# A change to a kernel

A Trainium2 kernel in Tile. Each change is traced through the code before it is run; then its result is given, and at the end why.

## The inputs

From the reference program:

~~~python
kernel_name = 'mk_xattn_ffn_d2_seqx_r4_0d2c97'
~~~

The reference program's inputs, by name, type and shape:

~~~text
x: float32 [4, 512, 256]
ctx_768: float32 [4, 1601, 192]
mask_BxS_bf1: bool [4, 512]
mask_BxS2_bf1: bool [4, 1601]
L0_xattn_Wq: float32 [256, 256]
L0_xattn_bq: float32 [256]
L0_xattn_Wk: float32 [192, 256]
L0_xattn_bk: float32 [256]
L0_xattn_Wv: float32 [192, 256]
L0_xattn_bv: float32 [256]
L0_xattn_Wo: float32 [256, 256]
L0_xattn_bo: float32 [256]
L0_ffn_Wg: float32 [256, 8]
L0_ffn_W11: float32 [8, 256, 512]
L0_ffn_W12: float32 [8, 256, 512]
L0_ffn_W2: float32 [8, 512, 256]
L1_xattn_Wq: float32 [256, 128]
L1_xattn_Wk: float32 [192, 128]
L1_xattn_Wv: float32 [192, 256]
L1_xattn_W_film_in: float32 [256, 512]
L1_xattn_b_film_in: float32 [512]
L1_xattn_W_film_out: float32 [256, 512]
L1_xattn_b_film_out: float32 [512]
L1_xattn_g_norm_in: float32 [256]
L1_xattn_b_norm_in: float32 [256]
L1_xattn_g_norm_out: float32 [256]
L1_xattn_b_norm_out: float32 [256]
L1_xattn_g_ffn: float32 [256]
L1_xattn_b_ffn: float32 [256]
L1_xattn_W1: float32 [256, 1024]
L1_xattn_b1: float32 [1024]
L1_xattn_W2: float32 [1024, 256]
L1_xattn_b2: float32 [256]
L1_xattn_log_dt: float32 [256]
L1_xattn_A_re: float32 [256, 64]
L1_xattn_A_im: float32 [256, 64]
L1_xattn_C_re: float32 [256, 64]
L1_xattn_C_im: float32 [256, 64]
L1_xattn_D_skip: float32 [256]
L1_xattn_mod_gate: float32 []
L1_ffn_Wq: float32 [16, 64, 256]
L1_ffn_Wk: float32 [16, 64, 256]
L1_ffn_Wv: float32 [8, 64, 256]
L1_ffn_Ws: float32 [16, 8, 256]
L1_ffn_Wd: float32 [16, 8, 256]
L1_ffn_Wo: float32 [8, 256, 64]
~~~

## The kernel

This version passes the check below. Parts that the changes do not touch are left out, as marked.

~~~python
import math
from contextlib import ExitStack
import numpy as np
import concourse.bass as bass
import concourse.tile as tile
from concourse import mybir
from concourse.masks import make_identity
from concourse._compat import with_exitstack
F32 = mybir.dt.float32
I32 = mybir.dt.int32
U8 = mybir.dt.uint8
AF = mybir.ActivationFunctionType
ALU = mybir.AluOpType
AX = mybir.AxisListType
PSUM = bass.MemoryType.PSUM
P = 128
B, S, C = 4, 512, 256
NT = B * S // P
QT = S // P
G, CKV = 1601, 192
NG = (G + P - 1) // P
GL = G - (NG - 1) * P
NKV = [(n * 512, min(512, G - n * 512)) for n in range((G + 511) // 512)]
EPS = 1e-5
AH, AD, AG = 16, 16, 4
CLAMP = 10000.0
FE, FI = 8, 512
XH, XD, TOPK = 4, 32, 32
XSCALE = 1.0 / math.sqrt(XD)
BIG = float(2.0**100)
TAKEN = -3.0e38
HID = 4 * C
NS = 64
SH, SD, SE = 16, 64, 8
TWO_PI = 2.0 * math.pi
PI_IN = 3.1415925
MAGIC = 12582912.0
# ... lines 38 to 40 left out
def load_attention(nc, a, wp, ident):
    w = {}
    w["wq"] = wp.tile([P, 2, 512], F32, name="wq")
    nc.sync.dma_start(w["wq"], a["a_wq"].rearrange("(k p) m -> p k m", p=P))
    w["bq"] = wp.tile([P, AG], F32, name="bq")
    nc.sync.dma_start(w["bq"], a["a_bq"])
    for n, width in (("wk", 512), ("wv", C)):
        w[n + "0"] = wp.tile([P, width], F32, name=n + "0", tag=n + "0")
        nc.sync.dma_start(w[n + "0"], a["a_" + n][0:P, :])
        w[n + "1"] = wp.tile([CKV - P + 1, width], F32, name=n + "1", tag=n + "1")
        nc.sync.dma_start(w[n + "1"], a["a_" + n][P:, :])
    w["wo"] = wp.tile([P, AG, C], F32, name="wo")
    nc.sync.dma_start(w["wo"], a["a_wo"].rearrange("(k p) m -> p k m", p=P))
    return w
def load_context(nc, a, pool, b):
    c0 = pool.tile([P, G], F32, name="c0", tag="c0")
    nc.sync.dma_start(c0, a["ctxT"][b, 0:P, :])
    c1 = pool.tile([CKV - P + 1, G], F32, name="c1", tag="c1")
    nc.sync.dma_start(c1[: CKV - P], a["ctxT"][b, P:CKV, :])
    nc.gpsimd.memset(c1[CKV - P :], 1.0)
    return c0, c1
def attend(nc, tc, a, xr, ident, ones, evac, normalized, flag):
    NU = 26
    LEAD = 34
    with ExitStack() as st:
        wp = st.enter_context(tc.tile_pool(name="a_w", bufs=1))
        p1 = st.enter_context(tc.tile_pool(name="a_1", bufs=1))
        p2 = st.enter_context(tc.tile_pool(name="a_2", bufs=2))
        p3 = st.enter_context(tc.tile_pool(name="a_3", bufs=3))
        ps_s = st.enter_context(tc.tile_pool(name="a_s", bufs=3, space=PSUM))
        ps_t = st.enter_context(tc.tile_pool(name="a_t", bufs=3, space=PSUM))
        ps_a = st.enter_context(tc.tile_pool(name="a_a", bufs=1, space=PSUM))
        ps_p = st.enter_context(tc.tile_pool(name="a_p", bufs=1, space=PSUM))
# ... lines 74 to 76 left out
        spread = wp.tile([4, P], F32, name="spread")
# ... lines 78 to 80 left out
        nms = [p1.tile([P, QT, P], F32, name=f"nm{i}", tag=f"nm{i}") for i in range(2)]
        for t in nms:
            nc.gpsimd.memset(t, 0.0)
        mx = p1.tile([P, B * AG, QT, 4, 4], F32, name="mx")
        sums = p1.tile([P, B * AG, 16], F32, name="sums")
        acc = ps_a.tile([P, S], F32, name="acc")
        nc.vector.memset(acc, 0.0)
        xnT, vs, kTs, qTs, qms, oNs, ous = {}, {}, {}, {}, {}, {}, {}
        def queries_in(b):
            xn = normalized([xr[b * QT + i] for i in range(QT)])
            xnT[b] = p2.tile([P, 2, S], F32, name="xnT", tag="xnT")
            for k in range(2):
                tp = ps_p.tile([P, QT, P], F32, name="tp", tag="pj")
                for i, s in enumerate(xn):
                    nc.tensor.transpose(tp[:, i, :], s[:, k * P : (k + 1) * P], ident)
                evac(xnT[b][:, k, :], tp.rearrange("p a b -> p (a b)"))
        def values(b, c):
            c0, c1 = ctx_sb[b]
            if c == 0:
                vs[b] = p2.tile([P, NG, AH, AD + 1], F32, name="v", tag="v")
                nc.gpsimd.memset(vs[b][:, :, :, AD : AD + 1], 1.0)
            v = vs[b]
            pv = ps_p.tile([P, 2, C], F32, name="pv", tag="pj")
            for i in range(min(2, NG - c)):
                wd = P if c + i < NG - 1 else GL
                cols = slice((c + i) * P, (c + i) * P + wd)
                nc.tensor.matmul(pv[:wd, i, :], c0[:, cols], w["wv0"], start=True, stop=False)
                nc.tensor.matmul(pv[:wd, i, :], c1[:, cols], w["wv1"], start=False, stop=True)
            if c + 1 < NG:
                evac(v[:, c : c + 2, :, 0:AD], pv.rearrange("p c (h d) -> p c h d", d=AD))
            else:
                evac(v[:GL, c, :, 0:AD], pv[:GL, 0, :].rearrange("p (h d) -> p h d", d=AD))
        def keys(gi, n):
            b, g = divmod(gi, AG)
            c0, c1 = ctx_sb[b]
            if n == 0:
                kTs[gi] = p3.tile([P, G], F32, name="kT", tag="kT")
            o, wd = NKV[n]
            cols = slice(g * P, (g + 1) * P)
            pk = ps_p.tile([P, 512], F32, name="pk", tag="pj")
            nc.tensor.matmul(pk[:, :wd], w["wk0"][:, cols], c0[:, o : o + wd], start=True, stop=False)
            nc.tensor.matmul(pk[:, :wd], w["wk1"][:, cols], c1[:, o : o + wd], start=False, stop=True)
            evac(kTs[gi][:, o : o + wd], pk[:, :wd])
        def queries(gi):
            b, g = divmod(gi, AG)
            pq = ps_p.tile([P, S], F32, name="pq", tag="pj")
            for k in range(2):
                nc.tensor.matmul(
                    pq, w["wq"][:, k, g * P : (g + 1) * P], xnT[b][:, k, :], start=(k == 0), stop=(k == 1)
                )
            qTs[gi] = p3.tile([P, S], F32, name="qT", tag="qT")
            nc.vector.tensor_scalar(qTs[gi], pq, w["bq"][:, g : g + 1], AD**-0.5, ALU.add, ALU.mult)
        def projections(gi):
            b, g = divmod(gi, AG)
            todo = []
            if g == 0:
                todo.append(lambda: queries_in(b))
            todo.append(lambda: queries(gi))
            todo += [lambda n=n: keys(gi, n) for n in range(len(NKV))]
            todo += [lambda c=c: values(b, c) for c in range(0, NG, 2) if g == min(1, c // 6)]
            return todo
        def maxima_mm(gi, u, pair):
            for j in (2 * pair, 2 * pair + 1):
                rows = slice(32 * j, 32 * j + AD)
                pss = ps_s.tile([P, 512], F32, name="pss", tag="pss")
                if u < 12:
                    qt, n = divmod(u, 3)
                    o, wd = NKV[n]
                    nc.tensor.matmul(
                        pss[:, :wd], qTs[gi][rows, qt * P : (qt + 1) * P], kTs[gi][rows, o : o + wd],
                        start=True, stop=True,
                    )
                    nc.vector.tensor_reduce(mx[:, gi, qt, j, n : n + 1], pss[:, :wd], AX.X, ALU.max)
                else:
                    o, wd = NKV[3]
                    for qt in range(QT):
                        nc.tensor.matmul(
                            pss[:, qt * wd : (qt + 1) * wd], qTs[gi][rows, qt * P : (qt + 1) * P],
                            kTs[gi][rows, o : o + wd], start=True, stop=True,
                        )
                    nc.vector.tensor_reduce(
                        mx[:, gi, :, j, 3], pss[:, : QT * wd].rearrange("p (q w) -> p q w", q=QT), AX.X, ALU.max
                    )
                yield
        def row_max(gi):
            nc.vector.tensor_reduce(
                nms[gi % 2].rearrange("p q (j r) -> p q j r", r=32)[:, :, :, AD], mx[:, gi], AX.X, ALU.max, negate=True
            )
        def shifted(gi):
            tp = ps_p.tile([P, QT, P], F32, name="tp", tag="pj")
            for qt in range(QT):
                nc.tensor.transpose(tp[:, qt, :], nms[gi % 2][:, qt, :], ident)
            qms[gi] = p2.tile([P, S], F32, name="qm", tag="qm")
            nc.vector.tensor_tensor(qms[gi], tp.rearrange("p a b -> p (a b)"), qTs[gi], ALU.add)
        def weights_mm(gi, c, pair, pT):
            wd = P if c < NG - 1 else GL
            for j in (2 * pair, 2 * pair + 1):
                rows = slice(32 * j, 32 * j + AD + 1)
                pst = ps_t.tile([P, S], F32, name="pst", tag="pst")
                nc.tensor.matmul(
                    pst[:wd, :], kTs[gi][rows, c * P : c * P + wd], qms[gi][rows, :], start=True, stop=True
                )
                nc.scalar.activation(pT[:wd, j, :], pst[:wd, :], AF.Exp)
                yield
        def gather(gi, c, pT):
            b, g = divmod(gi, AG)
            wd = P if c < NG - 1 else GL
            for j in range(4):
                nc.tensor.matmul(
                    acc[32 * j : 32 * j + AD + 1, :], vs[b][:wd, c, AG * g + j, :], pT[:wd, j, :],
                    start=(c == 0), stop=(c == NG - 1), tile_position=(0, 32 * j),
                )
        def taken(gi):
            ou = p2.tile([P, S], F32, name="ou", tag="ou")
            nc.scalar.copy(ou, acc)
            nc.sync.dma_start(sums[:, gi, :], ou.rearrange("(j r) q -> j r q", r=32)[:, AD, :])
            rs = p2.tile([P, 16], F32, name="rs", tag="rs")
            nc.vector.reciprocal(rs, sums[:, gi, :])
            r4 = p2.tile([4, S], F32, name="r4", tag="r4")
            nc.sync.dma_start(r4, rs)
            ous[gi] = (ou, r4)
        def scaled(gi):
            b, g = divmod(gi, AG)
            ou, r4 = ous.pop(gi)
            if g == 0:
                oNs[b] = p2.tile([P, AG, S], F32, name="oN", tag="oN")
            bc = ps_p.tile([P, S], F32, name="bc", tag="pj")
            nc.tensor.matmul(bc, spread, r4, start=True, stop=True)
            nc.vector.tensor_tensor(oNs[b][:, g, :], bc, ou, ALU.mult)
        def output(b, qt):
            po = ps_p.tile([P, C], F32, name="po", tag="pj")
            for g in range(AG):
                nc.tensor.matmul(
                    po, oNs[b][:, g, qt * P : (qt + 1) * P], w["wo"][:, g, :], start=(g == 0), stop=(g == AG - 1)
                )
            nc.vector.tensor_tensor(xr[b * QT + qt], po, xr[b * QT + qt], ALU.add)
        def s_unit(s):
            gi, i = divmod(s, NU)
            return maxima_mm(gi, i // 2, 1 - i % 2) if gi < B * AG else iter(())
        for f in projections(0) + projections(1):
            f()
        todo = []
        for s in range(0, LEAD, 2):
            x, y = s_unit(s), s_unit(s + 1)
            for _ in range(2):
                next(x), next(y)
            if s + 2 == NU:
                row_max(0)
            if s + 2 == NU + 4:
                shifted(0)
        late = {}
        def at(t, f):
            late.setdefault(t, []).append(f)
        pTs = {}
        n_slots = B * AG * NU
        for t in range(n_slots + 26):
            gi, i = divmod(t, NU)
            c, pair = divmod(i, 2)
            if i == 2 and gi + 2 < B * AG:
                if gi % AG == 0 and gi // AG + 1 < B:
                    ctx_sb[gi // AG + 1] = load_context(nc, a, p2, gi // AG + 1)
                todo += projections(gi + 2)
            if gi < B * AG:
                if pair == 0:
                    pTs[gi, c] = p3.tile([P, 4, S], F32, name="pT", tag="pT")
                x, y = weights_mm(gi, c, pair, pTs[gi, c]), s_unit(t + LEAD)
                for _ in range(2):
                    next(x), next(y, None)
            s = t + LEAD + 1
            if s % NU == 0 and s // NU <= B * AG:
                done = s // NU - 1
                row_max(done)
                at(t + 4, lambda done=done: shifted(done))
            if pair == 0 and t >= 4:
                g2, i2 = divmod(t - 4, NU)
                if g2 < B * AG:
                    gather(g2, i2 // 2, pTs.pop((g2, i2 // 2)))
                    if i2 // 2 == NG - 1:
                        taken(g2)
                        at(t + 11, lambda g2=g2: scaled(g2))
                        if g2 % AG == AG - 1:
                            for qt in range(QT):
                                at(t + 13 + 2 * qt, lambda b=g2 // AG, qt=qt: output(b, qt))
            for f in late.pop(t, ()):
                f()
            if todo and pair == 1:
                todo.pop(0)()
        assert not todo and not late
        m = p1.tile([P, B * AG * QT * 4], F32, name="m")
        nc.vector.tensor_reduce(m, mx.rearrange("p g q j n -> p (g q j) n"), AX.X, ALU.max)
        low = p1.tile([P, B * AG * QT * 4], F32, name="low")
        nc.vector.tensor_scalar(low, m, CLAMP, None, ALU.is_le)
        cnt = p1.tile([P, 2], F32, name="cnt")
        nc.vector.scalar_tensor_tensor(low, m, 104.0 - CLAMP, low, ALU.is_ge, ALU.mult, accum_out=cnt[:, 0:1])
        one = p1.tile([P, B * AG * 16], F32, name="one")
        nc.vector.tensor_scalar(one, sums.rearrange("p g c -> p (g c)"), 0.5, None, ALU.is_ge)
        nc.vector.tensor_reduce(cnt[:, 1:2], one, AX.X, ALU.add)
        pn = ps_p.tile([P, 2], F32, name="pn", tag="pj")
# ... lines 279 to 281 left out
def attend_any(nc, tc, a, xr, ident, ones, evac, normalized, to_channels):
    with ExitStack() as st:
        wp = st.enter_context(tc.tile_pool(name="g_w", bufs=1))
        p1 = st.enter_context(tc.tile_pool(name="g_1", bufs=1))
        p2 = st.enter_context(tc.tile_pool(name="g_2", bufs=2))
        ps_2 = st.enter_context(tc.tile_pool(name="g_p2", bufs=2, space=PSUM))
        ps_1 = st.enter_context(tc.tile_pool(name="g_p1", bufs=1, space=PSUM))
# ... lines 289 to 291 left out
        even = wp.tile([P, 2], F32, name="even")
        nc.gpsimd.memset(even, 1.0 / G)
        pick = wp.tile([P, 4, P], F32, name="pick")
        for j in range(4):
            nc.vector.tensor_copy(pick[:, j, :], ident[:, 32 * j + AD : 32 * j + AD + 1].to_broadcast([P, P]))
        spread = wp.tile([P, P], F32, name="spread")
# ... lines 298 to 301 left out
        oN = [p1.tile([P, AG, S], F32, name=f"oN{b}", tag=f"oN{b}") for b in range(B)]
        uni = p1.tile([P, B, AG], F32, name="uni")
        nans = p1.tile([P, B * AG, QT * 4 * len(NKV)], F32, name="nans")
        nm = p1.tile([P, QT, P], F32, name="nm")
        nc.gpsimd.memset(nm, 0.0)
        acc = ps_1.tile([P, S], F32, name="acc")
        nc.vector.memset(acc, 0.0)
        ua = ps_1.tile([P, 2], F32, name="ua")
        nc.vector.memset(ua, 0.0)
        for b in range(B):
            c0, c1 = load_context(nc, a, p1, b)
            xnT = p1.tile([P, 2, S], F32, name="xnT", tag="xnT")
            to_channels(xnT, normalized([xr[b * QT + i] for i in range(QT)]), ps_2, "pj")
            v = p1.tile([P, NG, AH, AD + 1], F32, name="v", tag="v")
            nc.gpsimd.memset(v[:, :, :, AD : AD + 1], 1.0)
            for c in range(NG):
                wd = P if c < NG - 1 else GL
                cols = slice(c * P, c * P + wd)
                pv = ps_2.tile([P, C], F32, name="pv", tag="pj")
# ... lines 321 to 323 left out
            for g in range(AG):
                gi = b * AG + g
                cols = slice(g * P, (g + 1) * P)
                kT = p2.tile([P, G], F32, name="kT", tag="kT")
                for o, wd in NKV:
                    pk = ps_2.tile([P, 512], F32, name="pk", tag="pj")
# ... lines 330 to 332 left out
                pq = ps_2.tile([P, S], F32, name="pq", tag="pj")
                for k in range(2):
                    nc.tensor.matmul(pq, w["wq"][:, k, cols], xnT[:, k, :], start=(k == 0), stop=(k == 1))
                qT = p2.tile([P, S], F32, name="qT", tag="qT")
                nc.vector.tensor_scalar(qT, pq, w["bq"][:, g : g + 1], AD**-0.5, ALU.add, ALU.mult)
                mx = p2.tile([P, QT, 4, 4], F32, name="mx", tag="mx")
                for qt in range(QT):
                    for j in range(4):
                        rows = slice(32 * j, 32 * j + AD)
                        for n, (o, wd) in enumerate(NKV):
                            pss = ps_2.tile([P, 512], F32, name="pss", tag="pss")
# ... lines 344 to 346 left out
                            sc = p2.tile([P, 512], F32, name="sc", tag="sc")
                            nc.vector.tensor_copy(sc[:, :wd], pss[:, :wd])
                            nc.vector.tensor_reduce(mx[:, qt, j, n : n + 1], sc[:, :wd], AX.X, ALU.max)
                            junk = p2.tile([P, 512], F32, name="junk", tag="junk")
# ... lines 351 to 355 left out
                neg = p2.tile([P, QT, 4], F32, name="neg", tag="neg")
# ... lines 357 to 360 left out
                tp = ps_2.tile([P, QT, P], F32, name="tp", tag="pj")
                for qt in range(QT):
                    nc.tensor.transpose(tp[:, qt, :], nm[:, qt, :], ident)
                nmT = p2.tile([P, S], F32, name="nmT", tag="nmT")
                nc.vector.tensor_copy(nmT, tp.rearrange("p a b -> p (a b)"))
                shift = p1.tile([P, 4, S], F32, name="shift", tag="shift")
                for j in range(4):
                    pb = ps_2.tile([P, S], F32, name="pb", tag="pj")
                    nc.tensor.matmul(pb, pick[:, j, :], nmT, start=True, stop=True)
                    nc.vector.tensor_copy(shift[:, j, :], pb)
                for c in range(NG):
                    wd = P if c < NG - 1 else GL
                    pT = p2.tile([P, 4, S], F32, name="pT", tag="pT")
                    for j in range(4):
                        rows = slice(32 * j, 32 * j + AD)
                        pst = ps_2.tile([P, S], F32, name="pst", tag="pss")
# ... lines 377 to 392 left out
                ou = p2.tile([P, S], F32, name="ou", tag="ou")
                nc.scalar.copy(ou, acc)
                pb = ps_2.tile([P, S], F32, name="pb", tag="pj")
# ... lines 396 to 398 left out
        nan1 = p1.tile([P, 1], F32, name="nan1")
        nc.vector.tensor_reduce(nan1, nans.rearrange("p g c -> p (g c)"), AX.X, ALU.add)
        pn = ps_2.tile([P, 1], F32, name="pn", tag="pj")
        nc.tensor.matmul(pn, ones, nan1, start=True, stop=True)
        anynan = p1.tile([P, 1], I32, name="anynan")
        nc.vector.tensor_scalar(anynan, pn, 0.5, None, ALU.is_gt)
        for b in range(B):
# ... lines 406 to 408 left out
            for qt in range(QT):
                po = ps_2.tile([P, C], F32, name="po", tag="pj")
# ... lines 411 to 416 left out
def kernel_body(ctx: ExitStack, tc: tile.TileContext, a: dict, out: bass.AP):
    nc = tc.nc
    const = ctx.enter_context(tc.tile_pool(name="const", bufs=1))
    small = ctx.enter_context(tc.tile_pool(name="small", bufs=3))
    lnp = ctx.enter_context(tc.tile_pool(name="lnp", bufs=5))
    ident = const.tile([P, P], F32, name="ident")
    make_identity(nc, ident)
    ones = const.tile([P, P], F32, name="ones")
    nc.gpsimd.memset(ones, 1.0)
    nhalf = const.tile([P, 4], F32, name="nhalf")
    nc.gpsimd.memset(nhalf, -0.5)
    rev_i = const.tile([P, 8], I32, name="rev_i")
    nc.gpsimd.iota(rev_i, pattern=[[-1, 8]], base=8, channel_multiplier=0)
    rev = const.tile([P, 8], F32, name="rev")
    nc.vector.tensor_copy(rev, rev_i)
    xr = []
    for t in range(NT):
        x_t = const.tile([P, C], F32, name=f"xr{t}", tag=f"xr{t}")
# ... lines 435 to 437 left out
    def evac(dst, src):
        flip[0] ^= 1
        if flip[0]:
            nc.scalar.copy(dst, src)
        else:
            nc.vector.tensor_copy(dst, src)
    def ln_stats(srcs):
        n = len(srcs)
        st = small.tile([P, 4, 6], F32, name="ln_st", tag="ln_st")
        mv = small.tile([P, 4, 2], F32, name="ln_mv", tag="ln_mv")
        for i, s in enumerate(srcs):
            nc.vector.bn_stats(st[:, i, :], s)
            nc.vector.bn_aggr(mv[:, i, :], st[:, i, :])
        ve = small.tile([P, 4], F32, name="ln_ve", tag="ln_ve")
        nc.vector.tensor_scalar(ve[:, :n], mv[:, :n, 1], EPS, None, ALU.add)
        rs = small.tile([P, 4], F32, name="ln_rs", tag="ln_rs")
        nc.gpsimd.tensor_tensor(rs[:, :n], ve[:, :n], nhalf[:, :n], ALU.pow)
        return mv, rs
    def normalize(dsts, srcs):
        mv, rs = ln_stats(srcs)
        for i, (d, s) in enumerate(zip(dsts, srcs)):
            nc.vector.tensor_scalar(d, s, mv[:, i, 0:1], rs[:, i : i + 1], ALU.subtract, ALU.mult)
    def normalized(srcs):
        got = [lnp.tile([P, C], F32, name="ln_x", tag="ln_x") for _ in srcs]
        normalize(got, srcs)
        return got
    def to_channels(dst, srcs, psum, tag):
        for k in range(2):
            tp = psum.tile([P, 4, P], F32, name="tp", tag=tag)
            for i, s in enumerate(srcs):
                nc.tensor.transpose(tp[:, i, :], s[:, k * P : (k + 1) * P], ident)
            evac(dst[:, k, :], tp.rearrange("p a b -> p (a b)"))
    def top2_mask(pool, src, n, tag):
        def wide(v):
            return v.unsqueeze(2).to_broadcast([P, n, 8])
        rev_w = rev.unsqueeze(1).to_broadcast([P, n, 8])
        mask = pool.tile([P, n, 8], F32, name=f"{tag}_mask", tag=f"{tag}_mask")
        cur = src
        for k in range(2):
            top = pool.tile([P, n], F32, name=f"{tag}_top", tag=f"{tag}_top")
            nc.vector.tensor_reduce(top, cur, AX.X, ALU.max)
            t = pool.tile([P, n, 8], F32, name=f"{tag}_t", tag=f"{tag}_t")
            nc.vector.tensor_tensor(t, cur, wide(top), ALU.is_equal)
            nc.vector.tensor_tensor(t, t, rev_w, ALU.mult)
            first = pool.tile([P, n], F32, name=f"{tag}_first", tag=f"{tag}_first")
            nc.vector.tensor_reduce(first, t, AX.X, ALU.max)
            if k == 0:
                nc.vector.tensor_tensor(mask, t, wide(first), ALU.is_equal)
                rest = pool.tile([P, n, 8], F32, name=f"{tag}_rest", tag=f"{tag}_rest")
# ... lines 487 to 492 left out
    flag = const.tile([1, 1], I32, name="flag")
# ... lines 494 to 498 left out
    keep = mid.enter_context(tc.tile_pool(name="keep", bufs=1))
    kT4 = keep.tile([P, 4, C], F32, name="kT4")
    with ExitStack() as st:
        p1 = st.enter_context(tc.tile_pool(name="f_1", bufs=1))
        p2 = st.enter_context(tc.tile_pool(name="f_2", bufs=2))
        p3 = st.enter_context(tc.tile_pool(name="f_3", bufs=3))
        ps_h = st.enter_context(tc.tile_pool(name="f_h", bufs=2, space=PSUM))
        ps_1 = st.enter_context(tc.tile_pool(name="f_ps", bufs=1, space=PSUM))
        def load_expert(e):
            w11 = p2.tile([P, 2, FI], F32, name="w11", tag="w11")
            nc.sync.dma_start(w11, a["f_w11"][e].rearrange("(k p) i -> p k i", p=P))
            w12 = p2.tile([P, 2, FI], F32, name="w12", tag="w12")
            nc.sync.dma_start(w12, a["f_w12"][e].rearrange("(k p) i -> p k i", p=P))
            w2 = p2.tile([P, 4, C], F32, name="w2", tag="w2")
            nc.sync.dma_start(w2, a["f_w2"][e].rearrange("(k p) o -> p k o", p=P))
            return w11, w12, w2
        wg = p1.tile([P, 2, FE], F32, name="wg")
        nc.sync.dma_start(wg, a["f_wg"].rearrange("(k p) e -> p k e", p=P))
        xnT = [p1.tile([P, 2, S], F32, name=f"fx{b}", tag=f"fx{b}") for b in range(B)]
        pg = ps_1.tile([P, NT, FE], F32, name="pg", tag="pg")
# ... lines 519 to 526 left out
        sm = p1.tile([P, NT, FE], F32, name="sm")
        gm = p1.tile([P, NT], F32, name="gm")
        def wide(v):
            return v.unsqueeze(2).to_broadcast([P, NT, FE])
# ... lines 531 to 543 left out
        def s4_tile(name):
            return p1.tile([P, C], F32, name=name, tag=name)
        def twice(name, src):
            t = s4_tile(name)
            nc.gpsimd.dma_start(t[0:NS], src)
            nc.gpsimd.dma_start(t[NS:P], src)
            return t
# ... lines 551 to 608 left out
        u = p1.tile([P, C, 4], F32, name="u")
# ... lines 610 to 627 left out
        quarter = p1.tile([P, 1], F32, name="quarter")
        nc.gpsimd.memset(quarter[0:NS], 0.25)
        nc.gpsimd.memset(quarter[NS:P], 0.0)
        angle0 = p1.tile([P, 1], F32, name="angle0")
        ts(angle0, quarter, TWO_PI, None, ALU.mult)
        fmax = p1.tile([P, 1], F32, name="fmax")
        ts(fmax, quarter, 0.4999997, None, ALU.add)
        fmin = p1.tile([P, 1], F32, name="fmin")
        ts(fmin, quarter, -0.4999997, None, ALU.add)
        step_i = p1.tile([P, P], I32, name="step_i")
        nc.gpsimd.iota(step_i, pattern=[[1, P]], base=0, channel_multiplier=0)
        step = p1.tile([P, P], F32, name="step")
        nc.vector.tensor_copy(step, step_i)
        DB = C // FE
        def s4_block(i):
            ch = slice(i * DB, (i + 1) * DB)
            step_w = step.unsqueeze(1).to_broadcast([P, DB, P])
            v = p1.tile([P, DB, P], F32, name="s_v", tag="s_v")
            nc.gpsimd.tensor_tensor(v, ph[:, ch].unsqueeze(2).to_broadcast([P, DB, P]), step_w, ALU.mult)
            w = p2.tile([P, DB, P], F32, name="s_w", tag="s_w")
# ... lines 648 to 652 left out
            m = p1.tile([P, DB, P], F32, name="s_m", tag="s_m")
# ... lines 654 to 656 left out
            pk = ps_1.tile([P, DB, 4], F32, name="pk", tag="pk")
# ... lines 658 to 661 left out
        for e in range(FE):
# ... lines 663 to 665 left out
            for b in range(B):
                hT = p2.tile([P, 4, S], F32, name="hT", tag="hT")
                for i in range(4):
                    cols = slice(i * P, (i + 1) * P)
                    pa = ps_h.tile([P, S], F32, name="pa", tag="pa")
                    pb = ps_h.tile([P, S], F32, name="pb", tag="pb")
# ... lines 672 to 675 left out
                    sg = p3.tile([P, S], F32, name="sg", tag="sg")
                    nc.scalar.activation(sg, pa, AF.Silu)
                    nc.vector.tensor_tensor(hT[:, i, :], pb, sg, ALU.mult)
                for qt in range(QT):
                    t = b * QT + qt
                    po = ps_h.tile([P, 4, P], F32, name="po", tag="po")
# ... lines 682 to 686 left out
    keep2 = mid.enter_context(tc.tile_pool(name="keep2", bufs=1))
    xl = [keep2.tile([P, QT, C], F32, name=f"xl{b}", tag=f"xl{b}") for b in range(B)]
    ctT = [keep2.tile([P, 2, S], F32, name=f"ctT{b}", tag=f"ctT{b}") for b in range(B)]
    with ExitStack() as st:
        wp = st.enter_context(tc.tile_pool(name="x_w", bufs=1))
        p1 = st.enter_context(tc.tile_pool(name="x_1", bufs=1))
        p2 = st.enter_context(tc.tile_pool(name="x_2", bufs=2))
        ps_sc = st.enter_context(tc.tile_pool(name="x_sc", bufs=3, space=PSUM))
        ps_2 = st.enter_context(tc.tile_pool(name="x_ps2", bufs=2, space=PSUM))
        ps_1 = st.enter_context(tc.tile_pool(name="x_ps1", bufs=1, space=PSUM))
        def load_ctx2(b):
            c0 = p1.tile([P, G], F32, name="c0", tag="c0")
            nc.sync.dma_start(c0, a["ctxT"][b, 0:P, :])
            c1 = p1.tile([CKV - P, G], F32, name="c1", tag="c1")
            nc.sync.dma_start(c1, a["ctxT"][b, P:CKV, :])
            return c0, c1
        wq = wp.tile([P, 2, 2, P], F32, name="xwq")
        nc.sync.dma_start(wq, a["x_wq"].rearrange("(k p) (c m) -> p k c m", p=P, c=2))
        wk0 = wp.tile([P, 2, P], F32, name="xwk0")
        nc.sync.dma_start(wk0, a["x_wk"][0:P, :].rearrange("p (c m) -> p c m", c=2))
        wk1 = wp.tile([CKV - P, 2, P], F32, name="xwk1")
        nc.sync.dma_start(wk1, a["x_wk"][P:, :].rearrange("p (c m) -> p c m", c=2))
        wv0 = wp.tile([P, C], F32, name="xwv0")
        nc.sync.dma_start(wv0, a["x_wv"][0:P, :])
        wv1 = wp.tile([CKV - P, C], F32, name="xwv1")
        nc.sync.dma_start(wv1, a["x_wv"][P:, :])
        tmask = wp.tile([P, NT], U8, name="tmask")
        nc.sync.dma_start(tmask, a["tmask"])
        tm4 = wp.tile([P, NT], F32, name="tm4")
        nc.vector.tensor_scalar(tm4, tmask, 1.0 / XH, None, ALU.mult)
        nxt = load_ctx2(0)
        for b in range(B):
# ... lines 719 to 722 left out
            xlT = p2.tile([P, 2, S], F32, name="xlT", tag="xlT")
            to_channels(xlT, [xl[b][:, i, :] for i in range(QT)], ps_2, "am")
            mrow = p1.tile([P, G], U8, name="mrow", tag="mrow")
            qT = p2.tile([P, 2, S], F32, name="xqT", tag="xqT")
            kT = p1.tile([P, 2, G], F32, name="xkT", tag="xkT")
            for c in range(2):
                pq = ps_2.tile([P, 512], F32, name="pq", tag="mm")
# ... lines 730 to 732 left out
                for o, w in NKV:
                    pk = ps_2.tile([P, 512], F32, name="pk", tag="mm")
# ... lines 735 to 742 left out
            v = p1.tile([P, NG, C], F32, name="xv", tag="xv")
            for c in range(0, NG, 2):
                pv = ps_2.tile([P, 2, C], F32, name="pv", tag="mm")
# ... lines 746 to 754 left out
            for qt in range(QT):
                t = b * QT + qt
                es, dgs = [], []
                for h in range(XH):
                    rows = slice(64 * (h % 2), 64 * (h % 2) + XD + 1)
                    sc = p2.tile([P, G], F32, name="sc", tag="sc")
                    for o, w in NKV:
                        pss = ps_sc.tile([P, 512], F32, name="pss", tag="pss")
# ... lines 763 to 767 left out
                    top = small.tile([P, TOPK], F32, name="top", tag="top")
                    left = p2.tile([P, G], F32, name="left", tag="left")
# ... lines 770 to 775 left out
                    nb = small.tile([P, 1], F32, name="nb", tag="nb")
                    nc.vector.tensor_scalar(nb, top[:, 0:1], -XSCALE, None, ALU.mult)
                    et = small.tile([P, TOPK], F32, name="et", tag="et")
                    ssum = small.tile([P, 1], F32, name="ssum", tag="ssum")
                    nc.scalar.activation(et, top, AF.Exp, bias=nb, scale=XSCALE, accum_out=ssum)
                    rs = small.tile([P, 1], F32, name="xrs", tag="xrs")
                    nc.vector.reciprocal(rs, ssum)
                    dg = p1.tile([P, P], F32, name="dg", tag="dg", bufs=6)
                    nc.vector.tensor_scalar(dg, ident, rs, tm4[:, t : t + 1], ALU.mult, ALU.mult)
                    ex = p1.tile([P, G], F32, name="ex", tag="ex", bufs=5)
# ... lines 786 to 790 left out
                amT = p2.tile([P, NG, P], F32, name="amT", tag="amT")
                for c in range(0, NG, 4):
                    pm = ps_2.tile([P, 4, P], F32, name="pm", tag="am")
# ... lines 794 to 804 left out
                pc = ps_1.tile([P, 2, P], F32, name="pc", tag="pc")
# ... lines 806 to 812 left out
    with ExitStack() as st:
        wp = st.enter_context(tc.tile_pool(name="y_w", bufs=1))
        p1 = st.enter_context(tc.tile_pool(name="y_1", bufs=1))
        p2 = st.enter_context(tc.tile_pool(name="y_2", bufs=2))
        ps_a = st.enter_context(tc.tile_pool(name="y_a", bufs=6, space=PSUM))
        ps_t = st.enter_context(tc.tile_pool(name="y_t", bufs=2, space=PSUM))
        fwd = wp.tile([P, 4, 1024], F32, name="fwd")
        nc.sync.dma_start(fwd, a["dft"].rearrange("(k p) f -> p k f", p=P))
        wfi = wp.tile([P, 2, 2 * C], F32, name="wfi")
        nc.sync.dma_start(wfi, a["x_wfi"].rearrange("(k p) m -> p k m", p=P))
        wfo = wp.tile([P, 2, 2 * C], F32, name="wfo")
        nc.sync.dma_start(wfo, a["x_wfo"].rearrange("(k p) m -> p k m", p=P))
        bfi = wp.tile([1, 2 * C], F32, name="bfi")
        nc.sync.dma_start(bfi, a["x_bfi"])
        bfo = wp.tile([1, 2 * C], F32, name="bfo")
        nc.sync.dma_start(bfo, a["x_bfo"])
        b2 = wp.tile([1, C], F32, name="b2")
        nc.sync.dma_start(b2, a["x_b2"])
        gate = wp.tile([P, 1], F32, name="gate")
        nc.sync.dma_start(gate, a["x_gate"].to_broadcast([P, 1]))
        row = {}
        for name in ("gi", "bi", "go", "bo", "dskip"):
            row[name] = wp.tile([P, C], F32, name=f"row_{name}", tag=f"row_{name}")
            nc.sync.dma_start(row[name], a[f"x_{name}"].to_broadcast([P, C]))
        inv = wp.tile([P, 8, S], F32, name="inv")
        nc.sync.dma_start(inv, a["idft"].rearrange("(k p) t -> p k t", p=P))
        gf = wp.tile([P, 2], F32, name="gf")
        nc.sync.dma_start(gf, a["x_gf"])
        bf = wp.tile([P, 2], F32, name="bf")
        nc.sync.dma_start(bf, a["x_bf"])
        b1 = wp.tile([P, HID // P], F32, name="b1")
        nc.sync.dma_start(b1, a["x_b1"])
        w1 = wp.tile([P, 2, HID], F32, name="w1")
        nc.sync.dma_start(w1, a["x_w1"].rearrange("(k p) m -> p k m", p=P))
        w2 = wp.tile([P, HID // P, C], F32, name="xw2")
        nc.sync.dma_start(w2, a["x_w2"].rearrange("(k p) m -> p k m", p=P))
        kad = wp.tile([P, 4, 2, C], F32, name="kad")
        kbb = wp.tile([P, 4, C], F32, name="kbb")
        for f in range(4):
            px = ps_a.tile([P, 2, C], F32, name="px", tag="pa")
# ... lines 853 to 862 left out
        def over(r):
            return r.unsqueeze(1).to_broadcast([P, QT, C])
        for b in range(B):
            film = []
            for n, (w, bias) in enumerate(((wfi, bfi), (wfo, bfo))):
                fs = p1.tile([P, QT, C], F32, name=f"fs{n}", tag=f"fs{n}")
                fh = p1.tile([P, QT, C], F32, name=f"fh{n}", tag=f"fh{n}")
                for qt in range(QT):
                    pf = ps_a.tile([P, 2 * C], F32, name="pf", tag="pa")
# ... lines 872 to 877 left out
            xin = p2.tile([P, QT, C], F32, name="xin", tag="xin")
            normalize([xin[:, i, :] for i in range(QT)], [xl[b][:, i, :] for i in range(QT)])
            nc.vector.tensor_tensor(xin, xin, over(row["gi"]), ALU.mult)
# ... lines 881 to 883 left out
            yf = p1.tile([P, 8, C], F32, name="yf", tag="yf")
            for f in range(4):
                px = ps_a.tile([P, 2, C], F32, name="px", tag="pa")
# ... lines 887 to 892 left out
                m1 = p2.tile([P, 2, C], F32, name="m1", tag="m1")
                nc.vector.tensor_tensor(m1, px, kad[:, f, :, :], ALU.mult)
                m2 = p2.tile([P, 2, C], F32, name="m2", tag="m2")
# ... lines 896 to 898 left out
            xt = p1.tile([P, QT, C], F32, name="xt", tag="xt")
            nc.gpsimd.tensor_tensor(xin, xin, over(row["dskip"]), ALU.mult)
            for qt in range(QT):
                py = ps_a.tile([P, C], F32, name="py", tag="pa")
# ... lines 903 to 909 left out
            hT = p1.tile([P, 2, S], F32, name="yhT", tag="yhT")
            for k in range(2):
                tp = ps_t.tile([P, 4, P], F32, name="tp", tag="tp")
# ... lines 913 to 917 left out
            h1 = p1.tile([P, HID // P, S], F32, name="h1", tag="h1")
            for m in range(HID // P):
                ph1 = ps_a.tile([P, S], F32, name="ph1", tag="pa")
# ... lines 921 to 923 left out
            for qt in range(QT):
                po = ps_a.tile([P, C], F32, name="po", tag="pa")
# ... lines 926 to 929 left out
            yo = p1.tile([P, QT, C], F32, name="yo", tag="yo")
# ... lines 931 to 936 left out
    with ExitStack() as st:
        wp = st.enter_context(tc.tile_pool(name="d_w", bufs=1))
        p1 = st.enter_context(tc.tile_pool(name="d_1", bufs=1))
        p2 = st.enter_context(tc.tile_pool(name="d_2", bufs=2))
        p3 = st.enter_context(tc.tile_pool(name="d_3", bufs=4))
        ps_m = st.enter_context(tc.tile_pool(name="d_m", bufs=2, space=PSUM))
        ps_s = st.enter_context(tc.tile_pool(name="d_s", bufs=2, space=PSUM))
        ps_t = st.enter_context(tc.tile_pool(name="d_t", bufs=2, space=PSUM))
        ps_v = st.enter_context(tc.tile_pool(name="d_v", bufs=2, space=PSUM))
        def load_w(name, key, k, m):
            t = wp.tile([P, k, m], F32, name=name, tag=name)
            nc.sync.dma_start(t, a[key].rearrange("(k p) m -> p k m", p=P))
            return t
# ... lines 950 to 954 left out
        NH = SH * SD // P
        for b in range(B):
            xnT = p2.tile([P, 2, S], F32, name="dxT", tag="dxT")
            to_channels(xnT, normalized([xr[b * QT + i] for i in range(QT)]), ps_t, "tp")
            gv = p1.tile([P, QT * SH, SE], F32, name="gv", tag="gv")
            go = p1.tile([P, QT * SH, SE], F32, name="go", tag="go")
            pj = p1.tile([P, QT, SE, SD], F32, name="pj", tag="pj")
            for qt in range(QT):
                cols = slice(qt * P, (qt + 1) * P)
                pg = ps_m.tile([P, 2, SH, SE], F32, name="pg", tag="mm")
# ... lines 965 to 970 left out
                pp = ps_m.tile([P, SE * SD], F32, name="pp", tag="mm")
# ... lines 972 to 978 left out
            qT = p1.tile([P, NH, S], F32, name="dqT", tag="dqT")
            kT = p1.tile([P, NH, S], F32, name="dkT", tag="dkT")
            for m in range(NH):
                cols = slice(m * P, (m + 1) * P)
                pq = ps_m.tile([P, S], F32, name="pq", tag="mm")
# ... lines 984 to 986 left out
                pk = ps_m.tile([P, S], F32, name="pk", tag="mm")
# ... lines 988 to 990 left out
            v = p1.tile([P, QT, SH, SD], F32, name="dv", tag="dv")
            for qt in range(QT):
                for e in range(SE):
# ... lines 994 to 997 left out
                    else:
                        tmp = p3.tile([P, SH, SD], F32, name="tmp", tag="tmp")
                        nc.vector.tensor_tensor(tmp, m_w, p_w, ALU.mult)
                        nc.gpsimd.tensor_tensor(v[:, qt, :, :], v[:, qt, :, :], tmp, ALU.add)
            for it in range(QT):
                t = b * QT + it
                ao = p2.tile([P, SH, SD], F32, name="ao", tag="ao")
                for half in range(2):
                    pav = ps_v.tile([P, 8, SD], F32, name="pav", tag="pav")
                    sums = small.tile([P, 8], F32, name="sums", tag="sums")
                    for j in range(8):
                        h = half * 8 + j
                        rows = slice(64 * (h % 2), 64 * (h % 2) + SD)
                        pss = ps_s.tile([P, S], F32, name="pss", tag="pss")
# ... lines 1012 to 1014 left out
                        nm = small.tile([P, 1], F32, name="dnm", tag="dnm")
                        nc.vector.tensor_reduce(nm, pss, AX.X, ALU.max, negate=True)
                        pe = p3.tile([P, S], F32, name="pe", tag="pe")
                        nc.scalar.activation(pe, pss, AF.Exp, bias=nm, accum_out=sums[:, j : j + 1])
                        tp = ps_t.tile([P, 4, P], F32, name="tp", tag="tp")
                        for c in range(4):
                            nc.tensor.transpose(tp[:, c, :], pe[:, c * P : (c + 1) * P], ident)
                        pT = p3.tile([P, 4, P], F32, name="dpT", tag="dpT")
# ... lines 1023 to 1025 left out
                    rs = small.tile([P, 8], F32, name="drs", tag="drs")
# ... lines 1027 to 1030 left out
                agg = p2.tile([P, SE, SD], F32, name="agg", tag="agg")
                for h in range(SH):
# ... lines 1033 to 1036 left out
                    else:
                        tmp2 = p3.tile([P, SE, SD], F32, name="tmp2", tag="tmp2")
                        nc.vector.tensor_tensor(tmp2, m_w, a_w, ALU.mult)
                        nc.gpsimd.tensor_tensor(agg, agg, tmp2, ALU.add)
                tp = ps_t.tile([P, 4, P], F32, name="tp", tag="tp")
                for c in range(4):
                    nc.tensor.transpose(tp[:, c, :], agg[:, 2 * c : 2 * c + 2, :].rearrange("p e d -> p (e d)"), ident)
                aT = p2.tile([P, 4, P], F32, name="aT", tag="aT")
                evac(aT, tp)
                po = ps_m.tile([P, C], F32, name="po", tag="mm")
                for c in range(4):
                    nc.tensor.matmul(po, aT[:, c, :], wo[:, c, :], start=(c == 0), stop=(c == 3))
                ot = p2.tile([P, C], F32, name="ot", tag="ot")
                nc.vector.tensor_tensor(ot, po, xr[t], ALU.add)
                nc.sync.dma_start(out[t * P : (t + 1) * P, :], ot)
def _padded(w, heads, width, each):
    got = np.zeros((w.shape[0], heads, each), w.dtype)
    got[:, :, :width] = w.reshape(w.shape[0], heads, width)
    return got.reshape(w.shape[0], heads * each)
def _dft():
    t, f = np.arange(512), np.arange(512)
    w = 2.0 * np.pi * ((t[:, None] * f[None, :]) % 1024) / 1024
    re, im = np.cos(w), -np.sin(w)
    im[:, 0] = 1.0 - 2.0 * (t % 2)
    weight = np.where(f == 0, 1.0, 2.0) / 1024
    fwd = np.concatenate([re, im], 1)
    inv = np.concatenate([re * weight, im * weight], 1).T
    return fwd.astype(np.float32), np.ascontiguousarray(inv).astype(np.float32)
# ... lines 1065 to 1117 left out
def kernel(**inputs):
# ... lines 1119 to 1122 left out
    aps = {
        k[3:]: nc.dram_tensor(k, v.shape, mybir.dt.from_np(v.dtype), kind="ExternalInput").ap()
        for k, v in arrays.items()
    }
    out = nc.dram_tensor("out_0_dram", (B * S, C), F32, kind="ExternalOutput").ap()
# ... lines 1128 to 1132 left out
~~~

## The check

Each version is built for the chip and then run in the instruction-level simulator with its race detector on. The run must end, and the outputs must be finite and agree with the reference within bounds. A version can fail by a data race, a semaphore race, a deadlock, NaN or inf, wrong values, a read of memory that it has not written, or a refusal by the build. The simulator fills memory that was never written with NaN and refuses most reads of bytes that still belong to an earlier tile. Tile gives a tile its slot at its first write; tiles of one tag take their slots in the order in which the code first writes them, while other ready work may be reordered; a deadlock over slots is found when the kernel is built.

## Change 1, to the kernel above

~~~diff
--- before.py
+++ after.py
@@ -94,6 +94,7 @@
                 for i, s in enumerate(xn):
                     nc.tensor.transpose(tp[:, i, :], s[:, k * P : (k + 1) * P], ident)
                 evac(xnT[b][:, k, :], tp.rearrange("p a b -> p (a b)"))
+                yield
         def values(b, c):
             c0, c1 = ctx_sb[b]
             if c == 0:
@@ -106,10 +107,13 @@
                 cols = slice((c + i) * P, (c + i) * P + wd)
                 nc.tensor.matmul(pv[:wd, i, :], c0[:, cols], w["wv0"], start=True, stop=False)
                 nc.tensor.matmul(pv[:wd, i, :], c1[:, cols], w["wv1"], start=False, stop=True)
+                if i == 0 and c + 1 < NG:
+                    yield
             if c + 1 < NG:
                 evac(v[:, c : c + 2, :, 0:AD], pv.rearrange("p c (h d) -> p c h d", d=AD))
             else:
                 evac(v[:GL, c, :, 0:AD], pv[:GL, 0, :].rearrange("p (h d) -> p h d", d=AD))
+            yield
         def keys(gi, n):
             b, g = divmod(gi, AG)
             c0, c1 = ctx_sb[b]
@@ -119,8 +123,11 @@
             cols = slice(g * P, (g + 1) * P)
             pk = ps_p.tile([P, 512], F32, name="pk", tag="pj")
             nc.tensor.matmul(pk[:, :wd], w["wk0"][:, cols], c0[:, o : o + wd], start=True, stop=False)
+            if wd == 512:
+                yield
             nc.tensor.matmul(pk[:, :wd], w["wk1"][:, cols], c1[:, o : o + wd], start=False, stop=True)
             evac(kTs[gi][:, o : o + wd], pk[:, :wd])
+            yield
         def queries(gi):
             b, g = divmod(gi, AG)
             pq = ps_p.tile([P, S], F32, name="pq", tag="pj")
@@ -128,16 +135,19 @@
                 nc.tensor.matmul(
                     pq, w["wq"][:, k, g * P : (g + 1) * P], xnT[b][:, k, :], start=(k == 0), stop=(k == 1)
                 )
+                if k == 0:
+                    yield
             qTs[gi] = p3.tile([P, S], F32, name="qT", tag="qT")
             nc.vector.tensor_scalar(qTs[gi], pq, w["bq"][:, g : g + 1], AD**-0.5, ALU.add, ALU.mult)
+            yield
         def projections(gi):
             b, g = divmod(gi, AG)
             todo = []
             if g == 0:
-                todo.append(lambda: queries_in(b))
-            todo.append(lambda: queries(gi))
-            todo += [lambda n=n: keys(gi, n) for n in range(len(NKV))]
-            todo += [lambda c=c: values(b, c) for c in range(0, NG, 2) if g == min(1, c // 6)]
+                todo.append(queries_in(b))
+            todo.append(queries(gi))
+            todo += [keys(gi, n) for n in range(len(NKV))]
+            todo += [values(b, c) for c in range(0, NG, 2) if g == min(1, c // 6)]
             return todo
         def maxima_mm(gi, u, pair):
             for j in (2 * pair, 2 * pair + 1):
@@ -172,6 +182,7 @@
                 nc.tensor.transpose(tp[:, qt, :], nms[gi % 2][:, qt, :], ident)
             qms[gi] = p2.tile([P, S], F32, name="qm", tag="qm")
             nc.vector.tensor_tensor(qms[gi], tp.rearrange("p a b -> p (a b)"), qTs[gi], ALU.add)
+            yield
         def weights_mm(gi, c, pair, pT):
             wd = P if c < NG - 1 else GL
             for j in (2 * pair, 2 * pair + 1):
@@ -207,19 +218,23 @@
             bc = ps_p.tile([P, S], F32, name="bc", tag="pj")
             nc.tensor.matmul(bc, spread, r4, start=True, stop=True)
             nc.vector.tensor_tensor(oNs[b][:, g, :], bc, ou, ALU.mult)
+            yield
         def output(b, qt):
             po = ps_p.tile([P, C], F32, name="po", tag="pj")
             for g in range(AG):
                 nc.tensor.matmul(
                     po, oNs[b][:, g, qt * P : (qt + 1) * P], w["wo"][:, g, :], start=(g == 0), stop=(g == AG - 1)
                 )
+                if g == 1:
+                    yield
             nc.vector.tensor_tensor(xr[b * QT + qt], po, xr[b * QT + qt], ALU.add)
+            yield
         def s_unit(s):
             gi, i = divmod(s, NU)
             return maxima_mm(gi, i // 2, 1 - i % 2) if gi < B * AG else iter(())
         for f in projections(0) + projections(1):
-            f()
-        todo = []
+            for _ in f:
+                pass
         for s in range(0, LEAD, 2):
             x, y = s_unit(s), s_unit(s + 1)
             for _ in range(2):
@@ -227,16 +242,26 @@
             if s + 2 == NU:
                 row_max(0)
             if s + 2 == NU + 4:
-                shifted(0)
+                list(shifted(0))
+        due, todo, now = [], [], []
+        def step():
+            while True:
+                if not now:
+                    if not due and not todo:
+                        return
+                    now.append((due or todo).pop(0))
+                if next(now[0], now) is None:
+                    return
+                now.clear()
         late = {}
         def at(t, f):
             late.setdefault(t, []).append(f)
         pTs = {}
-        n_slots = B * AG * NU
-        for t in range(n_slots + 26):
+        n_steps = B * AG * NU
+        for t in range(n_steps + 40):
             gi, i = divmod(t, NU)
             c, pair = divmod(i, 2)
-            if i == 2 and gi + 2 < B * AG:
+            if i == 1 and gi + 2 < B * AG:
                 if gi % AG == 0 and gi // AG + 1 < B:
                     ctx_sb[gi // AG + 1] = load_context(nc, a, p2, gi // AG + 1)
                 todo += projections(gi + 2)
@@ -250,22 +275,25 @@
             if s % NU == 0 and s // NU <= B * AG:
                 done = s // NU - 1
                 row_max(done)
-                at(t + 4, lambda done=done: shifted(done))
+                at(t + 2, shifted(done))
+            due[:0] = late.pop(t, ())
             if pair == 0 and t >= 4:
                 g2, i2 = divmod(t - 4, NU)
                 if g2 < B * AG:
                     gather(g2, i2 // 2, pTs.pop((g2, i2 // 2)))
                     if i2 // 2 == NG - 1:
                         taken(g2)
-                        at(t + 11, lambda g2=g2: scaled(g2))
+                        at(t + 11, scaled(g2))
                         if g2 % AG == AG - 1:
                             for qt in range(QT):
-                                at(t + 13 + 2 * qt, lambda b=g2 // AG, qt=qt: output(b, qt))
-            for f in late.pop(t, ()):
-                f()
-            if todo and pair == 1:
-                todo.pop(0)()
-        assert not todo and not late
+                                at(t + 13 + 2 * qt, output(g2 // AG, qt))
+            if pair == 1:
+                step()
+                if 1.8 * (len(todo) + len(due)) > (NU - i) / 2:
+                    step()
+            if gi >= B * AG:
+                step()
+        assert not todo and not late and not due and not now
         m = p1.tile([P, B * AG * QT * 4], F32, name="m")
         nc.vector.tensor_reduce(m, mx.rearrange("p g q j n -> p (g q j) n"), AX.X, ALU.max)
         low = p1.tile([P, B * AG * QT * 4], F32, name="low")
~~~

### Trace

1. The hunks, in order.
 - `queries_in`, `values`, `keys`, `queries`: become generators with yields, mostly one in mid-unit and one at the end. They touch `xnT`, `v`, `kT`, `qT` and the single `pj` slot of `ps_p`.
 - `projections`: returns generator objects instead of lambdas.
 - `shifted`, `scaled`, `output`: also generators, using `pj`, `qm`, `oN` and `xr`.
 - Prologue: drains the generators with `for _ in f` and `list(shifted(0))`.
 - New `step()`, with the lists `due`, `todo`, `now`.
 - Main loop: `n_steps + 40` trips; projections are queued at `i == 1`; `shifted` is due at t+2; late units are put at the front of `due`; `step()` runs on odd slots, a second time under a length test, and in every slot of the tail.

2. Does `step()` handle a finished generator? `next(now[0], now)` gives None at a yield and the list `now` at exhaustion. The list is not None, so `now.clear()` runs and the loop picks the next unit. A unit parked at its last yield costs nothing extra. Only one unit is open at a time, so two `pj` tiles are never half built together. `pn` comes after all of them. The single PSUM slot is safe.

3. Are the closures bound correctly? `queries_in(b)`, `keys(gi, n)` and `output(g2 // AG, qt)` take their arguments at creation. `ctx_sb[b]` is looked up at the first `next`; `load_context` for batch 1 is emitted at gi=0, i=1, while target 4 begins at gi=2. This closes.

4. Costs in steps: `queries_in` 2, `queries` 2, `keys` 2,2,2,1 (the last width is 1601-1536=65, so it skips the middle yield), `values` 2 each except 1 for c=12. Targets with g=2 or 3 have five units and 9 steps; g=0 has nine units and 17 steps; g=1 has nine units and 16 steps. A second step needs 1.8*L > (26-i)/2, that is L at least 7,7,6,6,5,5,4,4,3,2,2,1,1 for i=1,3,...,25. L leaves out the unit in `now`.

5. Deadlines for target gi+2. `s_unit(t + LEAD)` reaches its maxima unit u=0 at i=18 of gi, since (gi+2)*26-34 = gi*26+18. u=0 reads `kTs` chunk n=0, u=1 (i=20) reads n=1, and u=2 (i=22) reads n=2, by `qt, n = divmod(u, 3)`. Therefore query and key 0 must be emitted by i=17, key 1 by i=19, key 2 by i=21. Key 3 has until u=12, at i=16 of the next group.

6. First trip, gi=0, target 2: i=1 q, 3 q, 5 and 7 k0, 9 and 11 k1, 13 and 15 k2, 17 k3, 19 `shifted(1)`. No second step is triggered. Every deadline is met. At gi=1, `scaled(0)` takes i=13, k2 takes 15 and 17, `shifted(2)` takes 19 and k3 takes 21. Met as well.

7. gi=2, target 4, nine units. i=1 both halves of `queries_in` (L=8); 3 both of q (L=7); 5 both of k0 (L=6); 7 k1a; 9 k1b and k2a (L=5); 11 k2b; 13 scaled and k3; 15 and 17 v0; 19 shifted and v2a; 21 v2b; 23 and 25 v4. Met, with nothing left over.

8. gi=3, target 5. i=1 q,q; 3 k0,k0; 5 k1,k1; 7 k2a; 9 k2b,k3; 11 v6a; 13 v6b and `scaled(2)` (L=4); 15 and 17 v8; 19 shifted and v10a; 21 v10b; 23 v12. Nothing is left over. The values of batch 1 are complete before gather needs them.

9. Can an output overtake `scaled(3)`, given that `due[:0]` puts newer units in front? At gi=4, `taken(3)` runs at i=2 (t=106, t-4=102=3*26+24), so scaled is due at i=13 and outputs at i=15,17,19,21. With five todo units at i=1 the length test stays false: 1 q, 3 q, 5 k0a, 7 k0b, 9 k1a, 11 k1b. At i=13 k1 is at its final yield, so `scaled(3)` is emitted at once. The order against output 0 holds here.

10. Does key 2 of target 6 still make its deadline in that same group? Left in todo are k2 and k3.
 - i=15: `due=[out0]`; step emits out0a; L=2, no second step.
 - i=17: out1 arrives; step emits out0b; L=3, 5.4 > 4.5, so out1a follows.
 - i=19: `late` holds out2 (queued at i=2), then `shifted(5)` (queued at i=17). Step emits out1b; L=4, so out2a.
 - i=21: out3 goes in front; step emits out2b; L=4, so out3a.
 
 After i=21, k2 has not begun, because `(due or todo)` always prefers `due`.

11. i=22 of gi=4 is t=126, s=160=6*26+4, hence gi=6, u=2, n=2, o=1024, wd=512. The matmul reads `kTs[gi][rows, o : o + wd]`, which is `kTs[6]` columns 1024 to 1535. The only writer under that name is the `evac(kTs[gi][:, o : o + wd], ...)` in `keys(6, 2)`. At i=23 the steps are out3b and `shifted(5)`; at i=25 they are k2a and k2b. The writer is thus emitted after the four heads' reads at t=126 and t=127.

12. Could the scheduler repair this? Dependencies follow program order; a read traced before its write becomes a write-after-read, so the later `evac` waits for the matmul. `kTs[6]` exists, because keys n=0 wrote its first columns at i=7, so Python raises no KeyError. The `kT` tag has three slots, and tile 6 takes over the one tile 3 had. Its columns 1024 to 1535 therefore still hold tile 3's bytes when read. That is a refused read, not merely a numeric difference.

13. Could a slot deadlock come first? `kTs[3]` is last read by `weights_mm(3, 12, ...)` at t=103, before `keys(6, 0)` starts at t=109. `qms` is written for group 5 at i=23, before its use at t=130. The `pj` units stay sequential. No cycle shows.

14. Other places, briefly: the pattern returns at gi=8 and 12, which have outputs again. In the tail, gi=16 steps in every slot, and 40 slots hold scaled and the outputs. `load_context` at gi=4 reuses batch 0's slot after all its projections. No earlier fault appears.

15. Weighing: the read of `kTs[6]` chunk 2 before its writer is fixed by the Python emission order, so it occurs on every schedule. Wrong maxima would only be a consequence if the read were allowed. The forecast is a refused read of bytes that the tile has not written and that still belong to an earlier `kT`.

Verdict before the run: it reads memory that it has not written, or goes out of bounds (chance of passing: 3 in 100).

### Result

The version read memory that it had not written, or went out of bounds.

~~~text
RuntimeError: Attempt to read data for sbuf tensor kT_2395 (id: 152) accessed memory that's potentially conflicting with
  - kT_1025 (line 121, id: 82)
~~~

## Trying a fix

Steps 10 to 12 hold: `kT_2395` (id 152), being read, fits `kTs[6]`, and `kT_1025` (line 121, id 82) fits `kTs[3]`, whose slot it took. The outputs must fall due after `keys(6, 2)`, yet leave the next group's keys in time; the same line serves groups 8 and 12.

~~~diff
--- before.py
+++ after.py
@@ -287,5 +287,5 @@
                         if g2 % AG == AG - 1:
                             for qt in range(QT):
-                                at(t + 13 + 2 * qt, output(g2 // AG, qt))
+                                at(t + 19 + 2 * qt, output(g2 // AG, qt))
             if pair == 1:
                 step()
~~~

In gi=4, key 2 of target 6 now takes i=15 and 17, `shifted(5)` 19, and outputs start at 21. The new risk is gi=5: outputs end at i=3, old key 3 comes at 5 (limit 15), then key 0 ends at 13, key 1 at 17 and key 2 at 21, its limit. The last outputs fall due at t=443 of 456 trips, so the lists drain. A pass is likely, with little slack. Chance of passing: 88 in 100.

The patched version passed the check.

The run confirms that the patched order passes the check; it was not run on a chip. The patch cures the fault: key chunk 2 is again written before its reads. It gives up the outputs' earlier slots, and part of them moves into the next group. "The outputs must fall due after `keys(6, 2)`" is too strong: another place to mend is `(due or todo).pop(0)` in `step()`, which could prefer keys near their deadline.

## Why change 1 failed

The deciding rule is the checker's: it refuses most reads of bytes that still belong to an earlier tile, this matmul's read of `kTs[6]` among them.

It bites here because dependencies follow the order in which the code emits its work. Before the change, each odd slot ran one whole `todo` unit apart from `late`, so outputs could not hold the keys back under the same `LEAD`.

A chip would take chunk maxima for qt=0 from stale keys. The shift cancels in the softmax unless it overflows, underflows or sets the flag, so output harm is unclear and not run.

The trace in hindsight. Steps 10 and 11 decided it. Recounted against `step()`: the thresholds and unit costs of step 4 (17, 16 and 9) and the walks of gi=0 to 4 all agree. The result settles the doubt of step 12 (refused read, no repair by the scheduler) and that of step 13 (no slot deadlock came first, as the program was built). The failing run did not reach gi=8 and 12 of step 14; the patched version passed the whole check, and no second fault showed.

To carry over. When a change turns whole work units into half-steps served from a priority queue, walk the group with the most priority units and compare the slot of each tile chunk's write with the slot of its first read under the fixed lead.
